# A change to a kernel

A Trainium2 kernel in raw Bass. Each change is traced through the code before it is run; then its result is given, and at the end why.

## The inputs

From the reference program:

~~~python
kernel_name = 'mk_adaln_d2_jaxref_r8_28c836'
~~~

The reference program's inputs, by name, type and shape:

~~~text
L0_attn_x: float32 [8, 256, 128]
L0_attn_w_qkv: float32 [384, 128]
L0_attn_w_gated: float32 [128, 128]
L0_attn_w_proj: float32 [128, 128]
L0_attn_gn_weight: float32 [128]
L0_attn_gn_bias: float32 [128]
L0_ffn_Wg: float32 [128, 8]
L0_ffn_W1: float32 [8, 128, 512]
L0_ffn_b1: float32 [8, 512]
L0_ffn_W2: float32 [8, 512, 128]
L0_ffn_b2: float32 [8, 128]
L0_c: float32 [8, 128]
L0_wmod: float32 [128, 768]
L1_attn_Wq: float32 [128, 128]
L1_attn_Wk: float32 [128, 128]
L1_attn_Wv: float32 [128, 128]
L1_attn_Wo: float32 [128, 128]
L1_ffn_router_w: float32 [8, 128]
L1_ffn_router_b: float32 [8]
L1_ffn_gate_w: float32 [8, 512, 128]
L1_ffn_up_w: float32 [8, 512, 128]
L1_ffn_down_w: float32 [8, 128, 512]
L1_c: float32 [8, 128]
L1_wmod: float32 [128, 768]
~~~

## The kernel

This version passes the check below. Parts that the changes do not touch are left out, as marked.

~~~python
from contextlib import ExitStack
import numpy as np
import concourse.bass as bass
from concourse import mybir
F32 = mybir.dt.float32
BF16 = mybir.dt.bfloat16
I32 = mybir.dt.int32
U32 = mybir.dt.uint32
ALU = mybir.AluOpType
ACT = mybir.ActivationFunctionType
AX_X = mybir.AxisListType.X
P = 128
NB, T, C = 8, 256, 128
H, HD = 16, 8
E, F = 8, 512
TOK = NB * T
NT = TOK // P
KT = T // P
FK = F // P
CHOICES = 2
TILES = (CHOICES * TOK + E * (P - 1)) // P
RING = 4
# ... lines 23 to 34 left out
CONST_COLS = [("ident", P), ("causal", P), ("same_head", P),
              ("head_avg", P), ("before", P), ("iota", P), ("expert_id", P), ("restart", P),
              ("quad", 4), ("den_rows", 8), ("stack_head", 1), ("steps128", 16), ("trash", TILES), ("tile_id", 32), ("pid1", 1)]
# ... lines 38 to 43 left out
def shape_constants():
# ... lines 45 to 67 left out
    put("den_rows", p[:, None] == 16 * np.arange(8)[None, :] + HD)
    put("stack_head", ((p - (P - 2 * H)) // 2)[:, None])
    put("before", p[:, None] < p[None, :])
    put("iota", p[None, :])
    put("expert_id", (p // NT)[None, :])
    put("restart", (p % NT != 0)[None, :])
    put("steps128", (P * np.arange(16))[None, :])
    put("trash", CHOICES * TOK + 1 + P * np.arange(TILES)[None, :] + p[:, None])
    put("tile_id", np.arange(2 * NT)[None, :])
    put("pid1", (p + 1)[:, None])
    return out.astype(np.float32), rotary.astype(np.float32)
def spread_rows(w):
    out = np.zeros((2, 4, 2, 16, C), w.dtype)
    out[:, :, :, 0:HD] = w.reshape(2, 2, 4, HD, C).transpose(0, 2, 1, 3, 4)
    return out.reshape(2 * P, C)
LAYER0_TOTAL = {
    **dict.fromkeys(("x_t_ps", "h_t", "v_ps", "x_mid", "out_ps", "w_out", "o_t", "h_mul",
                     "h2_ps", "h2_t", "logits_ps", "logits", "qk_ps", "var", "rstd",
                     "mix3_", "mixed_x", "v_"), NB),
    **dict.fromkeys(("stats", "mv", "xh", "h_tok", "mix1_", "mixed"), 2 * NB),
# ... lines 88 to 99 stand in the diff
def all_tiles(step):
    for n in range(TILES):
        step(n, n % RING, n // RING)
def split_layer(name):
    for at in (-1, -3):
        for base in (name[:at], name[:at - 1]):
            if base in LAYER0_TOTAL and name[at] in "01":
                return base, int(name[at]), name[at:][1:]
    return name, 0, ""
class Named(dict):
    def __init__(self, make):
        super().__init__()
# ... lines 112 to 115 left out
def at_least(eng, sem, count, base=0):
    if count > 0:
        eng.wait_ge(sem, count + base)
def cnt(b):
    return max(0, min(b + 1, NB))
def adaln_layers(nc, ins, out):
    ctx = ExitStack()
    with ctx:
        def sb(name, shape, dt=F32):
            return ctx.enter_context(nc.sbuf_tensor(name, [P] + shape, dt))
        def dram(name, shape, dt=F32):
            return nc.dram_tensor(name, shape, dt, kind="Internal").ap()
        handle = Named(lambda name: ctx.enter_context(nc.semaphore(name)))
        sem = Named(lambda name: handle["%s%s" % split_layer(name)[::2]])
        base = Named(lambda name: LAYER0_TOTAL[split_layer(name)[0]] * split_layer(name)[1]
                     if split_layer(name)[0] in LAYER0_TOTAL else 0)
# ... lines 132 to 143 left out
        tile_id_b = sb("tile_id_b", [CHOICES * NT], BF16)
# ... lines 145 to 154 left out
        b_now = sb("b_now", [RING, FK])
# ... lines 156 to 165 left out
        qk = sb("qk", [3, 2 * T])
# ... lines 167 to 195 left out
        weight = sb("weight", [CHOICES, NT])
        picked_b = sb("picked_b", [E, NT], BF16)
        tiles_before_b = sb("tiles_before_b", [E, NT], BF16)
        total_b = sb("total_b", [E], BF16)
# ... lines 200 to 203 left out
        slot = sb("slot", [CHOICES * NT])
        slot_i = sb("slot_i", [CHOICES * NT], I32)
        tile_i = sb("tile_i", [CHOICES * NT], I32)
        lane_i = sb("lane_i", [CHOICES * NT], I32)
        slot_tile = sb("slot_tile", [CHOICES * NT], BF16)
        slot_lane = sb("slot_lane", [CHOICES * NT], BF16)
        tile_exp_f = sb("tile_exp_f", [TILES])
        tile_exp = sb("tile_exp", [TILES], I32)
        ident_lo = sb("ident_lo", [TILES])
        ident_all = sb("ident_all", [TILES])
        empty = sb("empty", [TILES])
        empty_at = sb("empty_at", [TILES])
        wrap = sb("wrap", [TILES])
        src_f = sb("src_f", [TILES])
        src_row = sb("src_row", [TILES], U32)
        dst_row = sb("dst_row", [TILES], U32)
# ... lines 220 to 222 left out
        def guests(host, host_dt, layout):
# ... lines 224 to 230 left out
            for shape, dt in layout:
# ... lines 232 to 235 left out
                if len(shape) > 1:
                    names = [f"n{i}" for i in range(len(shape))]
                    v = v.rearrange(f"p ({' '.join(names)}) -> p {' '.join(names)}", **dict(zip(names, shape)))
# ... lines 239 to 248 left out
        y_mix, y_mix2, y_mix3, max_t, den_wide = guests(
            qk, F32, [([KT, C], F32)] * 3 + [([2, T], BF16), ([4, 8, 16], F32)])
# ... lines 251 to 256 left out
        w2_now, b2_now = guests(qk, F32, [([2, FK, C], F32), ([2, C], F32)])
        (y_pair,) = guests(rot, F32, [([2, CHOICES, KT, C], F32)])
        (last_pair,) = guests(stack_q[:, 0:2, :], BF16, [([CHOICES, NT, C], F32)])
        last_mix1, last_mix2, last_mix3 = guests(stack_k[:, 0:3, :], BF16, [([NT, C], F32)] * 3)
        (hot_vals,) = guests(parts, BF16, [([CHOICES * NT, 2, TILES], BF16)])
        (hot_lane,) = guests(rot, F32, [([4 * LANES, P], BF16)])
        hot_tile, ended = guests(rest, F32, [([CHOICES * NT, TILES], BF16), ([TILES, E], F32)])
        x_rows, y_rows, x_t, r_eq, r_idx, second, picked, upto = guests(
            probs, F32, [([RING, C], F32), ([RING, C], F32), ([2, P], F32)] + [([E, NT], F32)] * 5)
        B2, pick, place, place_c = guests(y_pad, F32, [([E, C], F32), ([CHOICES, E, NT], F32)] + [([E, NT], F32)] * 2)
        bank = [ctx.enter_context(nc.psum_tensor(f"bank{i}", [P, 512], F32)) for i in range(4)]
        pair = [ctx.enter_context(nc.psum_tensor(f"pair{i}", [P, 1024], F32)) for i in range(2)]
        P0, P1, P2, Y0 = bank
        HIDDEN = P1[:, :], P2[:, :]
        UP = Y0[:, :], pair[0][:, 0:512]
        Y_ROWS = pair[0][:, 512:512 + C], pair[1][:, 0:C]
# ... lines 273 to 279 stand in the diff
        block = ctx.enter_context(nc.Block())
        def exp_cells(g):
            s0, t0 = ((0, 0), (0, P), (P, P))[g % 3]
            return [(4 * (g // 3) + n, s0, t0, P) for n in range(4)]
        def is_diagonal(g):
            return g % 3 != 1
        def diagonals(b, g):
            return 8 * b + sum(is_diagonal(i) for i in range(g + 1))
        def half_bank(g):
            return pair[1][:, (g % 2) * 512:(g % 2 + 1) * 512]
        LAG = {0: dict(scores=1, back=2, route=3, last=4, logits=4), 1: dict(max_rows=2, mods=3, back=4, logits=5, last=5)}
        def stages(l, s):
            got = {"front": s, "next": s + 1} | {k: s - v for k, v in LAG[l].items()}
# ... lines 293 to 300 left out
        def _(sp):
# ... lines 302 to 318 left out
            def store_h(l, b):
                sp.wait_ge(sem[f"h_tok{l}"], base[f"h_tok{l}"] + 2 * (b + 1))
                sp.dma_start(h_d[l][b * T:(b + 1) * T, :].rearrange("(k p) c -> p k c", p=P), h_tok[:, b % 2])\
                  .then_inc(sem[f"h_stored{l}_{b % 2}"], 16)
            def store_parts(l, b):
                sp.wait_ge(sem[f"part3_{l}"], base[f"part3_{l}"] + b + 1)
                d = parts_d[l, b % 2]
                at_least(sp, sem[f"stacked{l}_{b % 2}"], 96 * (b // 2), base[f"stacked{l}_{b % 2}"])
                sp.dma_start(d.rearrange("a s d (h t) -> (d h) (a s) t", t=T),
                             parts[:, b % 2, :, :].rearrange("p a (s t) -> p (a s) t", s=2))\
                  .then_inc(sem[f"parts_out{l}_{b % 2}"], 16)
            def load_stacks(l, b):
                d = parts_d[l, b % 2]
                sp.wait_ge(sem[f"parts_out{l}_{b % 2}"], base[f"parts_out{l}_{b % 2}"] + 16 * (b // 2 + 1))
                if b == 0:
                    sp.wait_ge(sem["pv_0"], 4 * NB)
                    sp.wait_ge(sem["y_ps0"], TILES)
# ... lines 336 to 338 left out
                for k_part, n in ((0, 3), (1, 2), (2, 1)):
                    sp.dma_start(stack_q[row:row + n * HD, r, :], d[0:n, 0].rearrange("n d f -> d n f"))\
                      .then_inc(sem[f"stacked{l}_{b % 2}"], 16)
# ... lines 342 to 344 left out
                    sp.dma_start(stack_k[row:row + n * HD, r, :], k_src)\
                      .then_inc(sem[f"stacked{l}_{b % 2}"], 16)
                    row += n * HD
            def spread_heads():
                sp.wait_ge(sem["stack_heads"], 1)
                sp.wait_ge(sem["pv_0"], 4 * NB)
                sp.wait_ge(sem["y_ps0"], TILES)
                for r in range(STACKS):
                    sp.dma_start(stack_k[MAX_ROW:STACK_ROWS, r, :], stack_k[P - 2 * H:P, 0, :]).then_inc(sem["heads_spread"], 16)
            def stack_max(b):
                sp.wait_ge(sem["max_t"], b + 1)
                at_least(sp, sem["scores_exp"], SLOTS * cnt(b - STACKS))
# ... lines 357 to 371 stand in the diff
            def load_mod(l, b):
                at_least(sp, sem[f"h_tok{l}"], 2 * cnt(b - 4), base[f"h_tok{l}"])
                if b == 0:
                    sp.wait_ge(sem["mod_stored"], 16)
                    if l == 1:
                        sp.wait_ge(sem["h_tok0"], 2 * NB)
                sp.dma_start(mod_bc[:, b % 4, :].rearrange("p (k c) -> p k c", k=3),
                             mod_of(l, slice(2, 5), b).broadcast_to((P, 3, C))).then_inc(sem[f"mod_bc{b % 4}_{l}"], 16)
            def load_gb(l):
                if l == 1:
                    sp.wait_ge(sem["mix3_0"], NB)
                sp.dma_start(gb_bc[:, :, :], mod_of(l, 5, slice(0, NB)).broadcast_to((P, NB, C))).then_inc(sem[f"gb_bc{l}"], 16)
            sp.wait_ge(sem["mod_rows"], 1)
            sp.dma_start(mod_d, mod_rows[:, :]).then_inc(sem["mod_stored"], 16)
            for s in STEPS[0]:
                b = stages(0, s)
                if b["scores"] is not None:
                    load_mod(0, b["scores"])
                    if b["scores"] == 0:
                        load_gb(0)
                if b["route"] is not None:
                    store_h(0, b["route"])
            sp.wait_ge(sem["v_ps0"], NB)
            sp.dma_start(w_qk[:, :], ins["w_qk1"]).then_inc(sem["w1_in"], 16)
            sp.dma_start(w_v[:, :], ins["w_v1"]).then_inc(sem["w1_in"], 16)
# ... lines 397 to 409 stand in the diff
                    load_mod(1, b["mods"])
                if b["front"] is not None:
                    store_parts(1, b["front"])
                if b["max_rows"] is not None:
                    stack_max(b["max_rows"])
                if b["front"] is not None:
                    load_stacks(1, b["front"])
                if b["back"] is not None:
                    store_h(1, b["back"])
            load_gb(1)
            ov = out.rearrange("b (k p) c -> p b k c", p=P)
            for r in range(RING):
                sp.wait_ge(sem[f"scattered{r}_1"], base[f"scattered{r}_1"] + LAYER0_TOTAL[f"scattered{r}"])
            n = NT // LAST_LOADS
            src = ye_d[1][0:CHOICES * TOK, :].rearrange("(a h i p) c -> h p a i c", a=CHOICES, h=LAST_LOADS, p=P)
            for h in range(LAST_LOADS):
                for a in range(CHOICES):
                    sp.dma_start(last_pair[:, a, h * n:(h + 1) * n, :], src[h, :, a]).then_inc(sem[f"last_in{h}"], 16)
            for b in range(NB):
                sp.wait_ge(sem["mixed_x1"], base["mixed_x1"] + b + 1)
                sp.dma_start(ov[:, b], X[:, b * KT:(b + 1) * KT, :]).then_inc(sem["stored"], 16)
            sp.wait_ge(sem["stored"], 16 * NB)
        @block.tensor
        def _(pe):
            def transpose_x(l, b):
                pe.wait_ge(sem[f"xh{l}_0"], base[f"xh{l}_0"] + 2 * (b + 1))
                if b == 0 and l == 0:
                    pe.wait_ge(sem["consts_in"], 16)
                for k in range(KT):
                    i = pe.transpose(P0[:, k * P:(k + 1) * P], xh[:, 0, b % 2, k], const("ident"))
# ... lines 440 to 488 left out
            def keys_to_tokens(b):
# ... lines 490 to 492 left out
                pe.transpose(P1[:, 0:P], qk[:, b % 3, T:T + P], const("ident")).then_inc(sem["k_tok_ps"], 1)
# ... lines 494 to 507 left out
            def average_heads(b):
# ... lines 509 to 511 left out
                pe.matmul(P2[:, 0:2], const("head_avg"), gn_mv[:, :], start=True, stop=True).then_inc(sem["gn_avg_ps"], 1)
# ... lines 513 to 524 left out
            def transpose_h2(l, b):
                pe.wait_ge(sem[f"h_tok{l}"], base[f"h_tok{l}"] + 2 * (b + 1))
                for k in range(KT):
                    i = pe.transpose(P0[:, k * P:(k + 1) * P], h_tok[:, b % 2, k], const("ident"))
# ... lines 529 to 544 left out
            for s in STEPS[0]:
# ... lines 546 to 560 left out
                if s == 0:
                    pe.wait_ge(sem["mod_t"], 8)
                    pe.transpose(P1[:, 0:P], mod_pad[:, :], const("ident")).then_inc(sem["mod_rows_ps"], 1)
# ... lines 564 to 598 left out
            def routing(l):
                pe.wait_ge(sem[f"picked_b{l}"], base[f"picked_b{l}"] + 1)
                pe.wait_ge(sem[f"tiles_before_b{l}"], base[f"tiles_before_b{l}"] + 1)
# ... lines 602 to 604 left out
                pe.matmul(P0[:, 0:P], before_b[:, :], flat(picked_b), start=True, stop=False)
                pe.matmul(P0[:, 0:P], ones_b[:, :], flat(tiles_before_b), start=False, stop=True)\
                  .then_inc(sem[f"ranks_ps{l}"], 1)
                pe.wait_ge(sem[f"total_b{l}"], base[f"total_b{l}"] + 1)
                pe.matmul(P1[:, 0:E], ones_b[:, :], total_b[:, :], start=True, stop=True).then_inc(sem[f"counts_ps{l}"], 1)
                pe.wait_ge(sem[f"hot_vals{l}"], base[f"hot_vals{l}"] + 2)
                for n in range(CHOICES * NT):
                    pe.wait_ge(sem[f"hot_lane{l}"], base[f"hot_lane{l}"] + n + 1)
                    pe.matmul(P2[:, 0:2 * TILES], hot_lane[:, n % (4 * LANES), :], hot_vals[:, n].rearrange("p a j -> p (a j)"),
                              start=(n == 0), stop=(n == CHOICES * NT - 1)).then_inc(sem[f"slot_ps{l}"], 1)
            def expert_tiles(l):
                def transpose_rows(n, r, uses):
                    pe.wait_ge(sem[f"gathered{r}_{l}"], base[f"gathered{r}_{l}"] + 16 * (uses + 1))
                    pe.transpose(P0[:, 0:P], x_rows[:, r, :], const("ident")).then_inc(sem[f"x_t_e_ps{l}"], 1)
                def first(n, r):
# ... lines 620 to 624 left out
                    for which, (banks, done) in enumerate(((HIDDEN, f"hidden_ps{l}"), (UP, "up_ps"))[:l + 1]):
# ... lines 626 to 629 left out
                        i.then_inc(sem[done], 1)
                def second(n, r):
                    at_least(pe, sem[f"y_rows{l}"], n - 1, base[f"y_rows{l}"])
# ... lines 633 to 640 left out
                def step(n, r, uses):
                    first(n, r)
                    if exists(n + 1):
                        transpose_rows(n + 1, (r + 1) % RING, uses + (r + 1) // RING)
                    if exists(n - 1):
                        second(n - 1, (r - 1) % RING)
                transpose_rows(0, 0, 0)
                all_tiles(step)
                second(TILES - 1, (TILES - 1) % RING)
# ... lines 650 to 702 left out
            def dens_by_token(b):
                pe.wait_ge(sem["softmax_y"], b + 1)
                for k in range(4):
                    i = pe.matmul(P1[:, 8 * k:8 * k + 8], y_keep[:, b % 2, k * P:(k + 1) * P], const("den_rows"),
                                  start=True, stop=True)
                i.then_inc(sem["den_ps"], 1)
            def spread_dens(b):
                pe.wait_ge(sem["den_wide"], b + 2)
                for k in range(4):
                    i = pe.matmul(P1[:, k * P:(k + 1) * P], den_wide[:, k].rearrange("p r x -> p (r x)"), const("ident"), start=True, stop=True)
# ... lines 713 to 759 left out
        def _(ve):
            def norm_stats(l, which, b):
                tag = f"{l}_{which}"
# ... lines 763 to 768 left out
                ve.tensor_scalar(var_eps[:, which, :], mv[:, which, :, 1], EPS, None, ALU.add).then_inc(sem[f"var{tag}"], 1)
            def norm_apply(l, which, b):
                tag = f"{l}_{which}"
# ... lines 772 to 776 left out
                for k in range(KT):
                    ve.tensor_scalar(xh[:, which, b % 2, k], X[:, b * KT + k, :], mv[:, which, k, 0:1], rstd[:, which, k:k + 1],
                                     ALU.subtract, ALU.mult).then_inc(sem[f"xh{tag}"], 1)
            def read_logits(l, b):
                ve.wait_ge(sem[f"logits_ps{l}"], base[f"logits_ps{l}"] + b + 1)
                dst = logits[:, :, b * KT:(b + 1) * KT].rearrange("p e k -> p k e")
                src = (P2, P1)[l][:, 0:KT * E].rearrange("p (k e) -> p k e", e=E)
                if l == 0:
                    ve.tensor_copy(dst, src).then_inc(sem[f"logits{l}"], 1)
                else:
                    ve.tensor_tensor(dst, src, router_b[:, :].unsqueeze(1).broadcast_to((P, KT, E)), ALU.add)\
                      .then_inc(sem[f"logits{l}"], 1)
            def add_to_x(l, b):
                ve.wait_ge(sem[f"out_ps{l}"], base[f"out_ps{l}"] + b + 1)
                xs = X[:, b * KT:(b + 1) * KT, :]
                ve.tensor_tensor(xs, P1[:, 0:T].rearrange("p (k c) -> p k c", k=KT), xs, ALU.add)\
                  .then_inc(sem[f"x_mid{l}"], 1)
            def mask_scores(b, g):
# ... lines 795 to 798 left out
                ve.tensor_tensor(probs[:, 2 * (g % 2):2 * (g % 2) + 2, :].rearrange("p a (n t) -> p (a n) t", t=P),
                                 pair[g % 2][:, :].rearrange("p (n t) -> p n t", t=P),
                                 const("causal").unsqueeze(1).broadcast_to((P, 8, P)), ALU.mult).then_inc(sem["masked"], 1)
            def group_stats(b):
# ... lines 803 to 808 left out
                ve.scalar_tensor_tensor(out=gn_mv[:, 1:2], in0=gn_mv[:, 0:1], scalar=gn_mv[:, 0:1], in1=gn_mv[:, 1:2],
                                        op0=ALU.mult, op1=ALU.add).then_inc(sem["gn_sq"], 1)
            def group_var(b):
                ve.wait_ge(sem["gn_avg"], b + 1)
                ve.scalar_tensor_tensor(out=gn_ve[:, 0:1], in0=gn_avg[:, 0:1], scalar=gn_avg[:, 0:1], in1=gn_avg[:, 1:2],
                                        op0=ALU.mult, op1=ALU.subtract).then_inc(sem["gn_neg"], 1)
                ve.wait_ge(sem["gn_neg"], b + 1)
                ve.tensor_scalar(gn_ve[:, 1:2], gn_ve[:, 0:1], -1.0, EPS, ALU.mult, ALU.add).then_inc(sem["gn_var"], 1)
            def group_apply(b):
# ... lines 818 to 820 left out
                ve.tensor_tensor(gn_ab[:, 0:1], gn_rstd[:, :], gn[:, 0:1], ALU.mult).then_inc(sem["gn_a"], 1)
                ve.wait_ge(sem["gn_a"], b + 1)
                ve.scalar_tensor_tensor(out=gn_ab[:, 1:2], in0=gn_avg[:, 0:1], scalar=gn_ab[:, 0:1], in1=gn[:, 1:2],
                                        op0=ALU.mult, op1=ALU.subtract).then_inc(sem["gn_b"], 1)
                ve.wait_ge(sem["gn_b"], b + 1)
                at_least(ve, sem["o_t0"], b)
                ve.tensor_scalar(y_n[:, :], y_t[:, b % 3, :], gn_ab[:, 0:1], gn_ab[:, 1:2], ALU.mult, ALU.subtract)\
                  .then_inc(sem["y_n"], 1)
            def rotate(b):
# ... lines 830 to 833 left out
                ve.tensor_tensor(rot[:, 0], P0[:, :], rotary[:, 0], ALU.mult).then_inc(sem["rot_a"], 1)
                ve.wait_ge(sem["qks_ps"], b + 1)
                ve.tensor_tensor(rot[:, 1], P1[:, :], rotary[:, 1], ALU.mult).then_inc(sem["rot_b"], 1)
            def mask_state(b):
# ... lines 838 to 840 left out
                ve.tensor_tensor(by_quad(state[:, :]), P0[:, 0:C].rearrange("p (j q e) -> p j q e", j=4, q=4),
                                 by_quad(const("same_head")), ALU.mult).then_inc(sem["state"], 1)
# ... lines 843 to 854 left out
            ve.tensor_scalar(ready[:, :, :, 1], raw[:, :, :, 1], 1.0, None, ALU.add).then_inc(sem["mod_t"], 1)
# ... lines 856 to 862 left out
            ve.tensor_tensor(pos, pos, up, ALU.mult).then_inc(sem["mod_t"], 1)
            ve.wait_ge(sem["mod_t"], 7)
            ve.tensor_tensor(ready[:, :, :, 2], pos, low, ALU.add).then_inc(sem["mod_t"], 1)
# ... lines 866 to 901 left out
            def routing(l):
                steps = routing_steps
                def done(i):
                    i.then_inc(sem["routing"], 1)
                    steps[0] += 1
                    ve.wait_ge(sem["routing"], steps[0])
# ... lines 908 to 913 left out
                ids = const("expert_id").rearrange("p (e i) -> p e i", e=E)
                for choice, (src, top) in enumerate(((L, r_max), (second[:, :, :], r_max2))):
                    if choice == 1:
                        done(ve.scalar_tensor_tensor(out=second[:, :, :], in0=pick[:, 0], scalar=-BIG, in1=L,
                                                     op0=ALU.mult, op1=ALU.add))
                    done(ve.tensor_reduce(top[:, :], by_tile(src), AX_X, ALU.max))
                    done(ve.tensor_tensor(r_eq[:, :, :], src, over_e(top[:, :]), ALU.is_equal))
                    done(ve.scalar_tensor_tensor(out=r_idx[:, :, :], in0=r_eq[:, :, :], scalar=-64.0, in1=ids,
                                                 op0=ALU.mult, op1=ALU.add))
                    done(ve.tensor_reduce(r_min[:, :], by_tile(r_idx[:, :, :]), AX_X, ALU.min))
                    done(ve.tensor_tensor(pick[:, choice], r_idx[:, :, :], over_e(r_min[:, :]), ALU.is_equal))
                ve.tensor_tensor(gap[:, :], r_max2[:, :], r_max[:, :], ALU.subtract).then_inc(sem[f"gap{l}"], 1)
                done(ve.tensor_tensor(picked[:, :, :], pick[:, 0], pick[:, 1], ALU.add))
                ve.tensor_copy(picked_b[:, :, :], picked[:, :, :]).then_inc(sem[f"picked_b{l}"], 1)
                flat = lambda t: t[:, :, :].rearrange("p e i -> p (e i)")
                done(ve.tensor_tensor_scan(flat(upto), const("restart"), flat(picked), 0.0, ALU.mult, ALU.add))
                ve.tensor_tensor(tiles_before_b[:, :, :], upto[:, :, :], picked[:, :, :], ALU.subtract)\
                  .then_inc(sem[f"tiles_before_b{l}"], 1)
                ve.tensor_copy(total_b[:, :], upto[:, :, NT - 1]).then_inc(sem[f"total_b{l}"], 1)
                ve.wait_ge(sem[f"counts_ps{l}"], base[f"counts_ps{l}"] + 1)
                done(ve.tensor_tensor(over[:, :, :], P1[:, 0:E].unsqueeze(2).broadcast_to((P, E, 16)),
                                      const("steps128").unsqueeze(1).broadcast_to((P, E, 16)), ALU.is_gt))
                done(ve.tensor_reduce(n_tiles[:, :], over[:, :, :], AX_X, ALU.add))
                done(ve.tensor_tensor_scan(tile_end[:, :], ones[:, 0:E], n_tiles[:, :], 0.0, ALU.mult, ALU.add))
                done(ve.tensor_tensor(tile_start[:, :], tile_end[:, :], n_tiles[:, :], ALU.subtract))
                ve.wait_ge(sem[f"ranks_ps{l}"], base[f"ranks_ps{l}"] + 1)
                done(ve.scalar_tensor_tensor(out=place[:, :, :], in0=tile_start[:, :].unsqueeze(2).broadcast_to((P, E, NT)),
                                             scalar=float(P), in1=P0[:, 0:P].rearrange("p (e i) -> p e i", e=E),
                                             op0=ALU.mult, op1=ALU.add))
                for choice in range(CHOICES):
                    done(ve.tensor_tensor(place_c[:, :, :], pick[:, choice], place[:, :, :], ALU.mult))
                    done(ve.tensor_reduce(slot[:, choice * NT:(choice + 1) * NT], by_tile(place_c[:, :, :]), AX_X, ALU.add))
                done(ve.tensor_copy(slot_i[:, :], slot[:, :]))
                ve.tensor_scalar(tile_i[:, :], slot_i[:, :], 7, None, ALU.logical_shift_right).then_inc(sem[f"gap{l}"], 1)
                done(ve.tensor_scalar(lane_i[:, :], slot_i[:, :], P - 1, None, ALU.bitwise_and))
                ve.wait_ge(sem[f"gap{l}"], base[f"gap{l}"] + 2)
                ve.tensor_copy(slot_tile[:, :], tile_i[:, :]).then_inc(sem[f"gap{l}"], 1)
                done(ve.tensor_copy(slot_lane[:, :], lane_i[:, :]))
                ve.wait_ge(sem[f"gap{l}"], base[f"gap{l}"] + 3)
                i = (ve.tensor_tensor(hot_tile[:, :, :], slot_tile[:, :].unsqueeze(2).broadcast_to((P, CHOICES * NT, TILES)),
                                      iota_b[:, 0:TILES].unsqueeze(1).broadcast_to((P, CHOICES * NT, TILES)),
# ... lines 955 to 957 left out
                ve.tensor_scalar(hot_vals[:, :, 0, :], hot_tile[:, :, :], const("pid1"), None, ALU.mult)\
                  .then_inc(sem[f"hot_vals{l}"], 1)
                for n in range(0, CHOICES * NT, LANES):
                    at_least(ve, sem[f"slot_ps{l}"], n - 3 * LANES, base[f"slot_ps{l}"])
                    ve.tensor_tensor(hot_lane[:, n % (4 * LANES):n % (4 * LANES) + LANES, :],
                                     iota_b[:, :].unsqueeze(1).broadcast_to((P, LANES, P)),
                                     slot_lane[:, n:n + LANES].unsqueeze(2).broadcast_to((P, LANES, P)), ALU.is_equal)\
                      .then_inc(sem[f"hot_lane{l}"], LANES)
                done(ve.tensor_tensor(ended[:, :, :], tile_end[:, :].unsqueeze(1).broadcast_to((P, TILES, E)),
                                      const("iota")[:, 0:TILES].unsqueeze(2).broadcast_to((P, TILES, E)), ALU.is_le))
                done(ve.tensor_reduce(tile_exp_f[:, :], ended[:, :, :], AX_X, ALU.add))
                ve.tensor_scalar(tile_exp[:, :], tile_exp_f[:, :], float(E - 1), None, ALU.min).then_inc(sem[f"tile_exp{l}"], 1)
                ve.wait_ge(sem[f"slot_ps{l}"], base[f"slot_ps{l}"] + CHOICES * NT)
                done(ve.tensor_copy(ident_lo[:, :], P2[:, 0:TILES]))
                done(ve.scalar_tensor_tensor(out=ident_all[:, :], in0=P2[:, TILES:2 * TILES], scalar=float(P), in1=ident_lo[:, :],
                                             op0=ALU.mult, op1=ALU.add))
                done(ve.tensor_scalar(wrap[:, :], ident_all[:, :], TOK + 0.5, -float(TOK), ALU.is_gt, ALU.mult))
# ... lines 975 to 984 stand in the diff
                ve.tensor_tensor(weight[:, 1, :], gap_exp[:, :], weight[:, 0, :], ALU.mult).then_inc(sem[f"weights{l}"], 1)
            def expert_tiles(l):
                def copy_second(n, r):
                    e = ve.value_load(tile_exp[0:1, bass.ds(n, 1)], min_val=0, max_val=E - 1)
                    ve.tensor_copy(w2_now[:, r % 2], W2[:, bass.ds(e, 1), :, :].rearrange("p e k c -> p (e k) c"))\
                      .then_inc(sem[f"w2_now{l}"], 1)
                    if l == 0:
                        ve.tensor_copy(b2_now[:, r % 2, :], B2[:, bass.ds(e, 1), :]).then_inc(sem["w2_now0"], 1)
                def keep_rows(n, r, uses):
                    if l == 0:
                        ve.wait_ge(sem["w2_now0"], 2 * n + 2)
                    at_least(ve, sem[f"scattered{r}_{l}"], 16 * uses, base[f"scattered{r}_{l}"])
                    ve.wait_ge(sem[f"y_ps{l}"], base[f"y_ps{l}"] + n + 1)
                    if l == 0:
                        ve.tensor_tensor(y_rows[:, r, :], Y_ROWS[r % 2], b2_now[:, r % 2, :], ALU.add).then_inc(sem["y_rows0"], 1)
                    else:
                        ve.tensor_copy(y_rows[:, r, :], Y_ROWS[r % 2]).then_inc(sem["y_rows1"], 1)
                def step(n, r, uses):
                    at_least(ve, sem[f"y_ps{l}"], n - 1, base[f"y_ps{l}"])
                    if l == 0:
                        ve.wait_ge(sem["w_now0"], 2 * n + 2)
                        ve.wait_ge(sem["hidden_ps0"], n + 1)
                        for k in range(FK // 2):
                            i = ve.tensor_scalar(hid_t[:, r % 2, k * P:(k + 1) * P], HIDDEN[r % 2][:, k * P:(k + 1) * P],
                                                 b_now[:, r, k:k + 1], 0.0, ALU.add, ALU.max)
                        i.then_inc(sem["hid_t0"], 1)
                    else:
                        ve.wait_ge(sem["act_hid1"], base["act_hid1"] + n + 1)
                        ve.wait_ge(sem["up_ps"], n + 1)
                        ve.tensor_tensor(hid_t[:, r % 2, :], UP[r % 2], hid_g[:, r % 2, :], ALU.mult).then_inc(sem["hid_t1"], 1)
                    if exists(n - 1):
                        keep_rows(n - 1, (r - 1) % RING, uses - (r == 0))
                    if l == 0:
                        at_least(ve, sem["y_rows0"], n)
                    if exists(n + 1):
                        copy_second(n + 1, r + 1)
                ve.wait_ge(sem[f"tile_exp{l}"], base[f"tile_exp{l}"] + 1)
# ... lines 1022 to 1024 left out
                keep_rows(TILES - 1, (TILES - 1) % RING, (TILES - 1) // RING)
            def mix(l, b):
                for k in range(KT):
                    ve.wait_ge(sem[f"mix1_{l}"], base[f"mix1_{l}"] + 2 * b + k + 1)
                    at_least(ve, sem[f"mix3_{l}"], b, base[f"mix3_{l}"])
                    ve.scalar_tensor_tensor(out=y_mix2[:, k, :], in0=y_pair[:, b % 2, 1, k],
                                            scalar=weight[:, 1, b * KT + k:b * KT + k + 1], in1=y_mix[:, k, :],
                                            op0=ALU.mult, op1=ALU.add).then_inc(sem[f"mixed{l}"], 1)
            def mix_into_x(l, b):
                ve.wait_ge(sem[f"mix3_{l}"], base[f"mix3_{l}"] + b + 1)
                xs = X[:, b * KT:(b + 1) * KT, :]
                ve.tensor_tensor(xs, xs, y_mix3[:, :, :], ALU.add).then_inc(sem[f"mixed_x{l}"], 1)
# ... lines 1037 to 1049 left out
            def split_max(b):
# ... lines 1051 to 1053 left out
                ve.tensor_scalar(hi, row_max[:, :, :], -1.0, None, ALU.mult).then_inc(sem["max_hi"], 1)
                ve.wait_ge(sem["max_hi"], b + 1)
                ve.scalar_tensor_tensor(out=lo, in0=row_max[:, :, :], scalar=-1.0, in1=hi, op0=ALU.mult, op1=ALU.subtract)\
# ... lines 1057 to 1063 left out
                at_least(ve, sem["den_wide"], b + 1)
                ve.reciprocal(den_inv[:, :, :].rearrange("p k r -> p (k r)"), P1[:, 0:32]).then_inc(sem["den_inv"], 1)
            def divide(b):
                ve.wait_ge(sem["spread_ps"], b + 1)
                at_least(ve, sem["out_ps1"], b, base["out_ps1"])
                ve.tensor_tensor(o_wide[:, :, :].rearrange("p a t -> p (a t)"), y_keep[:, b % 2, :], P1[:, :], ALU.mult)\
# ... lines 1070 to 1112 left out
            for b in range(NB + 2):
                if b < NB:
                    for k in range(KT):
                        i = b * KT + k
                        ve.wait_ge(sem["mix1_1"], base["mix1_1"] + i + 1)
                        ve.scalar_tensor_tensor(out=last_mix2[:, i, :], in0=last_pair[:, 1, i, :], scalar=weight[:, 1, i:i + 1],
                                                in1=last_mix1[:, i, :], op0=ALU.mult, op1=ALU.add).then_inc(sem["mixed1"], 1)
                if b >= 2:
                    xs = slice((b - 2) * KT, (b - 1) * KT)
                    ve.wait_ge(sem["mix3_1"], base["mix3_1"] + b - 1)
                    ve.tensor_tensor(X[:, xs, :], X[:, xs, :], last_mix3[:, xs, :], ALU.add).then_inc(sem["mixed_x1"], 1)
        @block.scalar
        def _(act):
# ... lines 1126 to 1132 left out
            def split_heads(b):
                act.wait_ge(sem["qk0"], b + 1)
                at_least(act, sem["scores0"], 4 * cnt(b - 2))
                for j in range(4):
                    i = act.activation(q_heads[b % 2][:, j, :], qk[:, b % 3, 0:T], ACT.Copy, scale=const("quad")[:, j:j + 1])
                i.then_inc(sem["q_heads"], 1)
            def first_part(l, b):
                at_least(act, sem[f"parts_out{l}_{b % 2}"], 16 * (b // 2), base[f"parts_out{l}_{b % 2}"])
# ... lines 1141 to 1199 left out
            def expert_tiles(l):
# ... lines 1201 to 1203 left out
                def copy_first(n, r, e):
                    if l == 0:
                        act.copy(b_now[:, r, :], B1[:, bass.ds(e, 1), :].rearrange("p e k -> p (e k)")).then_inc(sem["w_now0"], 1)
                        act.copy(w_now[:, r % 2, 0, :], W1[:, bass.ds(e, 1), :].rearrange("p e f -> p (e f)"))\
                           .then_inc(sem["w_now0"], 1)
                    else:
                        act.copy(w_now[:, r % 2, 0, :], W1[:, bass.ds(e, 1), :].rearrange("p e f -> p (e f)"))\
                           .then_inc(sem["w_now1"], 1)
                        act.copy(w_now[:, r % 2, 1, :], W_up[:, bass.ds(e, 1), :].rearrange("p e f -> p (e f)"))\
                           .then_inc(sem["w_now1"], 1)
                def expert_of(n):
                    return act.value_load(tile_exp[0:1, bass.ds(n, 1)], min_val=0, max_val=E - 1)
                def step(n, r, uses):
# ... lines 1217 to 1231 left out
                    if exists(n + 2):
                        copy_first(n + 2, (r + 2) % RING, e)
                act.wait_ge(sem[f"tile_exp{l}"], base[f"tile_exp{l}"] + 1)
                act.wait_ge(sem[f"experts{l}_in"], 16 * (2 * E + 2 * (l == 0)))
                if l == 1:
                    act.wait_ge(sem["up_in"], 16 * E)
                for n in range(2):
                    copy_first(n, n, expert_of(n))
                    if n == 0:
                        keep_x_t(0, 0)
                all_tiles(step)
            def gap_exp_of(l):
# ... lines 1244 to 1250 stand in the diff
                    act.activation(y_mix[:, k, :], y_pair[:, b % 2, 0, k], ACT.Copy, scale=weight[:, 0, b * KT + k:b * KT + k + 1])\
                       .then_inc(sem[f"mix1_{l}"], 1)
            act.wait_ge(sem["scores0"], 4 * NB)
            b2 = ins["b2"].rearrange("(a e) c -> a (e c)", a=1)
            act.dma_start(B2[:, :, :].rearrange("p e c -> p (e c)"), b2.broadcast_to((P, E * C))).then_inc(sem["experts0_in"], 16)
            gap_exp_of(0)
            expert_tiles(0)
            act.wait_ge(sem["y_ps0"], TILES)
            act.wait_ge(sem["w_now0"], 2 * TILES)
            act.wait_ge(sem["w2_now0"], 2 * TILES)
            for s in STEPS[1]:
                b = stages(1, s)
# ... lines 1263 to 1297 left out
                            act.wait_ge(sem["den_wide"], 1)
                        act.copy(den_wide[:, :, :, 0:HD].rearrange("p k r x -> p (k r) x"),
                                 den_inv[:, :, :].rearrange("p k r -> p (k r)").unsqueeze(2).broadcast_to((P, 32, HD)))\
                           .then_inc(sem["den_wide"], 1)
# ... lines 1302 to 1322 left out
        def _(gp):
            def inverse_root(l, which, b):
                gp.wait_ge(sem[f"var{l}_{which}"], base[f"var{l}_{which}"] + b + 1)
                gp.tensor_tensor(rstd[:, which, :], var_eps[:, which, :], half_neg[:, :], ALU.pow)\
                  .then_inc(sem[f"rstd{l}_{which}"], 1)
            def modulate_rows(l, b):
                gp.wait_ge(sem[f"xh{l}_1"], base[f"xh{l}_1"] + 2 * (b + 1))
                gp.wait_ge(sem[f"mod_bc{b % 4}_{l}"], base[f"mod_bc{b % 4}_{l}"] + 16 * (b // 4 + 1))
                wide = lambda k: mod_bc[:, b % 4, k * C:(k + 1) * C].unsqueeze(1).broadcast_to((P, KT, C))
                at_least(gp, sem[f"h_stored{l}_{b % 2}"], 16 * (b // 2), base[f"h_stored{l}_{b % 2}"])
                at_least(gp, sem[f"h2_ps{l}"], cnt(b - 2), base[f"h2_ps{l}"])
                gp.tensor_tensor(h_tmp[:, :, :], xh[:, 1, b % 2], wide(2), ALU.mult).then_inc(sem[f"h_mul{l}"], 1)
                gp.wait_ge(sem[f"h_mul{l}"], base[f"h_mul{l}"] + b + 1)
                gp.tensor_tensor(h_tok[:, b % 2], h_tmp[:, :, :], wide(1), ALU.add).then_inc(sem[f"h_tok{l}"], 2)
            def scale_w_out(l, b):
# ... lines 1338 to 1341 left out
                gp.wait_ge(sem[f"mod_bc{b % 4}_{l}"], base[f"mod_bc{b % 4}_{l}"] + 16 * (b // 4 + 1))
                if l == 0:
                    at_least(gp, sem["out_ps0"], cnt(b - 2))
                    gp.tensor_tensor(w_out[:, b % 2, :], w_proj[:, :], mod_bc[:, b % 4, 0:C], ALU.mult).then_inc(sem["w_out0"], 1)
                else:
                    at_least(gp, sem["out_ps1"], b, base["out_ps1"])
                    gp.tensor_tensor(w_out_wide[:, :, :], w_proj_wide[:, :, :],
                                     mod_bc[:, b % 4, 0:C].unsqueeze(1).broadcast_to((P, 2, C)), ALU.mult).then_inc(sem["w_out1"], 1)
# ... lines 1350 to 1359 left out
            for dst, name in ((before_b, "before"), (iota_b, "iota"), (ident_b, "ident"), (tile_id_b, "tile_id")):
                gp.tensor_copy(dst[:, :], const(name)).then_inc(sem["bf16_consts"], 1)
# ... lines 1362 to 1365 left out
            gp.tensor_scalar(stack_k[:, 0, :].rearrange("p (h t) -> p h t", h=H),
                             const("iota")[:, 0:H].unsqueeze(2).broadcast_to((P, H, T)), const("stack_head"), None, ALU.is_equal).then_inc(sem["stack_heads"], 1)
            for s in STEPS[0]:
# ... lines 1369 to 1374 left out
                if a is not None:
# ... lines 1376 to 1378 left out
                    gp.tensor_tensor(qk[:, a % 3, :], rot[:, 0], rot[:, 1], ALU.add).then_inc(sem["qk0"], 1)
                if z is not None:
# ... lines 1381 to 1383 left out
                    gp.tensor_tensor(o_t[:, z % 2, :], y_n[:, :], sgate[:, z % 6, :], ALU.mult).then_inc(sem["o_t0"], 1)
# ... lines 1385 to 1390 left out
            def expert_tiles(l):
                def gather(n):
                    at_least(gp, sem[f"x_t_e_ps{l}"], n - RING + 1, base[f"x_t_e_ps{l}"])
                    gp.indirect_dma_start(out=x_rows[:, n % RING, :], out_offset=None, in_=h_d[l],
                                          in_offset=bass.IndirectOffsetOnAxis(ap=src_row[:, n:n + 1], axis=0))\
                      .then_inc(sem[f"gathered{n % RING}_{l}"], 16)
                def scatter(n):
                    gp.wait_ge(sem[f"y_rows{l}"], base[f"y_rows{l}"] + n + 1)
                    gp.indirect_dma_start(out=ye_d[l], out_offset=bass.IndirectOffsetOnAxis(ap=dst_row[:, n:n + 1], axis=0),
                                          in_=y_rows[:, n % RING, :], in_offset=None)\
                      .then_inc(sem[f"scattered{n % RING}_{l}"], 16)
                gp.wait_ge(sem[f"gap{l}"], base[f"gap{l}"] + 4)
                gp.tensor_tensor(hot_vals[:, :, 1, :], hot_tile[:, :, :],
                                 tile_id_b[:, :].unsqueeze(2).broadcast_to((P, CHOICES * NT, TILES)), ALU.mult)\
                  .then_inc(sem[f"hot_vals{l}"], 1)
                gp.wait_ge(sem[f"src_row{l}"], base[f"src_row{l}"] + 1)
                for r in range(2):
# ... lines 1408 to 1418 stand in the diff
                gp.wait_ge(sem[f"mixed{l}"], base[f"mixed{l}"] + 2 * (b + 1))
                at_least(gp, sem[f"mixed_x{l}"], b, base[f"mixed_x{l}"])
                gp.tensor_tensor(y_mix3[:, :, :], y_mix2[:, :, :], gb_bc[:, b, :].unsqueeze(1).broadcast_to((P, KT, C)),
                                 ALU.mult).then_inc(sem[f"mix3_{l}"], 1)
            expert_tiles(0)
            for r in range(4):
                gp.memset(v_packed[r][:, :, :], 1.0).then_inc(sem["v_ones"], 1)
            gp.memset(den_wide[:, :, :, :], 1.0).then_inc(sem["den_wide"], 1)
            gp.wait_ge(sem["v_ones"], 4)
            for r in range(4):
                gp.memset(v_packed[r].rearrange("p k (q x) -> p (k q) x", q=8)[:, :, 16:32], 0.0).then_inc(sem["v_ones"], 1)
            for s in STEPS[1]:
# ... lines 1431 to 1440 stand in the diff
                        cells = probs[:, i % 4, :].rearrange("p (n t) -> p n t", t=P)
                        gp.affine_select(out=cells, in_=cells, compare_op=ALU.is_ge, fill=0.0, base=0,
                                         pattern=[[0, 4], [1, P]], channel_multiplier=-1)\
                          .then_inc(sem["probs_causal"], 1)
                    if g == 1 and n is not None and n > 0:
                        inverse_root(1, 0, n)
                    if g == 2 and z is not None:
                        scale_w_out(1, z)
                    if g == 5 and a is not None:
                        third_part(1, a)
                    if g == 7 and 0 <= s and s + 2 < NB:
                        mix3(0, s + 2)
# ... lines 1453 to 1458 left out
            for b in range(NB):
                rows = slice(b * KT, (b + 1) * KT)
                gp.wait_ge(sem["mixed1"], base["mixed1"] + 2 * (b + 1))
                gp.tensor_tensor(last_mix3[:, rows, :], last_mix2[:, rows, :],
                                 gb_bc[:, b, :].unsqueeze(1).broadcast_to((P, KT, C)), ALU.mult).then_inc(sem["mix3_1"], 1)
# ... lines 1464 to 1501 left out
~~~

## The check

Each version is built for the chip and then run in the instruction-level simulator with its race detector on. The run must end, and the outputs must be finite and agree with the reference within bounds. A version can fail by a data race, a semaphore race, a deadlock, NaN or inf, wrong values, a read of memory that it has not written, or a refusal by the build. The simulator fills memory that was never written with NaN and refuses most reads of bytes that still belong to an earlier tile.

## Change 1, to the kernel above

~~~diff
--- before.py
+++ after.py
@@ -88,12 +88,12 @@
     **dict.fromkeys(("x_t", "x_t_e_ps", "hidden_ps", "act_hid", "hid_t", "y_ps", "y_rows"), TILES),
     "w_now": 2 * TILES, "w2_now": 2 * TILES,
     **{f"{way}{r}": 16 * ((TILES - r + RING - 1) // RING) for way in ("gathered", "scattered") for r in range(RING)},
-    **dict.fromkeys(("ranks_ps", "counts_ps", "total_b", "picked_b", "tiles_before_b", "src_row", "dst_row", "tile_exp",
+    **dict.fromkeys(("ranks_ps", "counts_ps", "total_b", "picked_b", "tiles_before_b", "src_row", "tile_exp",
                      "gap_exp", "weights"), 1),
     "gap": 4,
     "pv_": 4 * NB, "slot_ps": CHOICES * NT, "hot_lane": CHOICES * NT, "hot_vals": 2, "gb_bc": 16,
     **{f"mod_bc{r}": 16 * NB // 4 for r in range(4)},
-    "h_stored": 16 * NB // 2, "pair_in": 32 * NB // 2,
+    "h_stored": 16 * NB // 2, "pair_in": 64 * NB // 2,
 }
 def exists(n):
     return 0 <= n < TILES
@@ -273,7 +273,7 @@
         parts_d = dram("parts_d", [2, 2, PARTS, 2, HD, H * T], BF16)
         mod_d = dram("mod_d", [P, C])
         h_d = [dram(f"h_d{l}", [TOK, C]) for l in range(2)]
-        ye_d = [dram(f"ye_d{l}", [CHOICES * TOK + TILES * P, C]) for l in range(2)]
+        ye_d = [dram("ye_d0", [TILES * P, C]), dram("ye_d1", [CHOICES * TOK + TILES * P, C])]
         def const(name):
             a, b = CONST_AT[name]
             return consts[:, a:b]
@@ -357,15 +357,10 @@
                 sp.dma_start(stack_q[MAX_ROW:STACK_ROWS, b % STACKS, :].rearrange("p (h t) -> p h t", h=H),
                              max_t[0:2 * H, b % 2, :].unsqueeze(1).broadcast_to((2 * H, H, T)))\
                   .then_inc(sem[f"max_in{b % 2}"], 16)
-            def load_pair(l, b):
-                if b == 0:
-                    for r in range(RING):
-                        sp.wait_ge(sem[f"scattered{r}_{l}"],
-                                   base[f"scattered{r}_{l}"] + LAYER0_TOTAL[f"scattered{r}"])
-                at_least(sp, sem[f"mixed{l}"], 2 * cnt(b - 2), base[f"mixed{l}"])
-                src = ye_d[l][0:CHOICES * TOK, :].rearrange("(a b k p) c -> b p a k c", a=CHOICES, k=KT, p=P)[b]
-                for a in range(CHOICES):
-                    sp.dma_start(y_pair[:, b % 2, a], src[:, a]).then_inc(sem[f"pair_in{l}_{b % 2}"], 16)
+            def store_tiles():
+                for n in range(TILES):
+                    sp.wait_ge(sem["y_rows0"], n + 1)
+                    sp.dma_start(ye_d[0][n * P:(n + 1) * P, :], y_rows[:, n % RING, :]).then_inc(sem[f"scattered{n % RING}_0"], 16)
             def mod_of(l, kinds, b):
                 rows = mod_d[0:2 * 6 * NB, :].rearrange("(l k b) c -> l k b c", l=2, k=6)
                 return rows[l:l + 1, kinds, b, :]
@@ -397,13 +392,9 @@
             sp.wait_ge(sem["w_out0"], NB)
             sp.wait_ge(sem["o_t0"], NB)
             sp.dma_start(w_proj_wide[:, :, :], ins["w_proj1"].rearrange("(a p) c -> p a c", a=2)).then_inc(sem["w1_in"], 16)
+            store_tiles()
             for s in STEPS[1]:
                 b = stages(1, s)
-                if s == -1:
-                    load_pair(0, 0)
-                    load_pair(0, 1)
-                elif s + 2 < NB:
-                    load_pair(0, s + 2)
                 if s == -1:
                     spread_heads()
                 if b["mods"] is not None:
@@ -975,10 +966,11 @@
                 done(ve.scalar_tensor_tensor(out=src_f[:, :], in0=wrap[:, :], scalar=-1.0, in1=ident_all[:, :],
                                              op0=ALU.add, op1=ALU.add))
                 ve.tensor_scalar(src_row[:, :], src_f[:, :], 0.0, None, ALU.max).then_inc(sem[f"src_row{l}"], 1)
-                done(ve.tensor_scalar(empty[:, :], ident_all[:, :], 0.5, None, ALU.is_lt))
-                done(ve.tensor_tensor(empty_at[:, :], empty[:, :], const("trash"), ALU.mult))
-                ve.scalar_tensor_tensor(out=dst_row[:, :], in0=empty_at[:, :], scalar=-1.0, in1=ident_all[:, :],
-                                        op0=ALU.add, op1=ALU.add).then_inc(sem[f"dst_row{l}"], 1)
+                if l == 1:
+                    done(ve.tensor_scalar(empty[:, :], ident_all[:, :], 0.5, None, ALU.is_lt))
+                    done(ve.tensor_tensor(empty_at[:, :], empty[:, :], const("trash"), ALU.mult))
+                    ve.scalar_tensor_tensor(out=dst_row[:, :], in0=empty_at[:, :], scalar=-1.0, in1=ident_all[:, :],
+                                            op0=ALU.add, op1=ALU.add).then_inc(sem[f"dst_row{l}"], 1)
                 ve.wait_ge(sem[f"gap_exp{l}"], base[f"gap_exp{l}"] + 1)
                 done(ve.tensor_scalar(gap_den[:, :], gap_exp[:, :], 1.0, None, ALU.add))
                 done(ve.reciprocal(weight[:, 0, :], gap_den[:, :]))
@@ -1244,7 +1236,7 @@
                 act.wait_ge(sem[f"gap{l}"], base[f"gap{l}"] + 1)
                 act.activation(gap_exp[:, :], gap[:, :], ACT.Exp).then_inc(sem[f"gap_exp{l}"], 1)
             def mix1(l, b):
-                act.wait_ge(sem[f"pair_in{l}_{b % 2}"], base[f"pair_in{l}_{b % 2}"] + 32 * (b // 2 + 1))
+                act.wait_ge(sem[f"pair_in{l}_{b % 2}"], base[f"pair_in{l}_{b % 2}"] + 64 * (b // 2 + 1))
                 act.wait_ge(sem[f"weights{l}"], base[f"weights{l}"] + 1)
                 for k in range(KT):
                     at_least(act, sem[f"mixed{l}"], 2 * (b - 1) + k + 1, base[f"mixed{l}"])
@@ -1408,11 +1400,23 @@
                     gp.wait_ge(sem[f"h_stored{l}_{r}"], base[f"h_stored{l}_{r}"] + 16 * (NB // 2))
                 for n in range(RING):
                     gather(n)
-                gp.wait_ge(sem[f"dst_row{l}"], base[f"dst_row{l}"] + 1)
+                if l == 1:
+                    gp.wait_ge(sem["dst_row1"], base["dst_row1"] + 1)
                 for n in range(TILES):
                     if n + RING < TILES:
                         gather(n + RING)
-                    scatter(n)
+                    if l == 1:
+                        scatter(n)
+            def gather_pair(b, i):
+                a, k = i // KT, i % KT
+                if b == 0 and i == 0:
+                    for r in range(RING):
+                        gp.wait_ge(sem[f"scattered{r}_0"], LAYER0_TOTAL[f"scattered{r}"])
+                at_least(gp, sem["mixed0"], 2 * cnt(b - 2))
+                gp.indirect_dma_start(out=y_pair[:, b % 2, a, k], out_offset=None, in_=ye_d[0],
+                                      in_offset=bass.IndirectOffsetOnAxis(
+                                          ap=slot_i[:, a * NT + b * KT + k:a * NT + b * KT + k + 1], axis=0))\
+                  .then_inc(sem[f"pair_in0_{b % 2}"], 16)
             def mix3(l, b):
                 if b == 0:
                     gp.wait_ge(sem[f"gb_bc{l}"], base[f"gb_bc{l}"] + 16)
@@ -1431,10 +1435,15 @@
                 b = stages(1, s)
                 a, z, n = b["front"], b["back"], b["next"]
                 if s == -1:
+                    for c in range(2):
+                        for i in range(CHOICES * KT):
+                            gather_pair(c, i)
                     mix3(0, 0)
                     inverse_root(1, 0, 0)
                     mix3(0, 1)
                 for g in range(SLOTS):
+                    if g < CHOICES * KT and 0 <= s and s + 2 < NB:
+                        gather_pair(s + 2, g)
                     w, i = group_at(s, g, EXP_LEAD)
                     if w is not None and is_diagonal(i):
                         gp.wait_ge(sem["exped"], SLOTS * w + i + 1)
~~~

### Trace

1. Hunks in order.
 - `LAYER0_TOTAL`: "dst_row" leaves the dict (its layer-1 base becomes 0), and "pair_in" goes from 32 to 64 per two batches.
 - `ye_d[0]` shrinks to `[TILES * P, C]`, which is 4992 rows; `ye_d[1]` is unchanged.
 - `load_pair` (SP) is removed. `store_tiles` (SP) is added: it reads the `y_rows` ring, writes `ye_d[0]` and increments `scattered{r}_0`.
 - SP calls `store_tiles()` before `STEPS[1]`, and the `load_pair` calls go.
 - Vector: `empty`, `empty_at` and `dst_row` are computed for l == 1 only.
 - `mix1` waits for 64 per use of `pair_in`.
 - GpSimd: the `dst_row` wait and `scatter(n)` run for l == 1 only. `gather_pair` reads `slot_i` and `ye_d[0]`, and writes `y_pair`.
 - GpSimd `STEPS[1]`: 8 gathers at s == -1, then four per step in g = 0..3.

2. Totals. TILES = (4096 + 8*127) // 128 = 39. A `dst_row` base of 0 is right, since layer 0 never increments it and layer 1 waits for 1. `pair_in0_{b%2}` receives 4 gathers * 16 = 64 per batch. For b = 0 `mix1` waits for 64, for b = 2 it waits for 128, and for b = 6 for 256, which is 64 * NB // 2. The counts close.

3. Does a row of `ye_d[0]` match `slot_i`? `place` is `tile_start * 128 + rank`, with rank counted by the strict `before` matrix plus earlier tiles. `slot` selects it through `pick`. Tile n, lane j is slot 128n + j, and `store_tiles` writes rows n*128 to (n+1)*128 from partitions 0..127. The column `a * NT + b * KT + k` is token b*256 + k*128 + p, the same token as in the removed rearrange of `ye_d`. The largest slot is below 39 * 128 = 4992, so it is in bounds, and all 39 tiles are written, so no row is unwritten. The values close.

4. Is `slot_i` visible to GpSimd before the gathers? It is written under `done(...)`, and Vector waits before it issues the instructions that raise `gap0` further. GpSimd waits for `gap{l}` >= 4 in `expert_tiles(0)`. That line closes it. Can two gathers of one buffer fill the count early? `mix1` waits for the full total of everything issued so far: the batch b+2 gathers are issued only after `mixed0` >= 2 * cnt(b), here for b+2 = 2 `2 * cnt(0)` = 2, which follows `mix1` of batch 0. This closes too.

5. Does SP reach `store_tiles` in time? `keep_rows` for tile 4 waits for `scattered0_0` >= 16. SP stores tile 0 once `y_rows0` >= 1, after waits on `w_out0` and `o_t0`, which belong to layer-0 attention. SP previously blocked at this same place on all of `scattered`, so nothing it issues later could have been needed by layer 0. Ring trip: tile 38 uses slot 2 with uses = 9, and waits for 144, which is tiles 2, 6, ..., 34. The totals are 160, 160, 160, 144 for r = 0..3, as in `LAYER0_TOTAL`. The ring closes.

6. Is `y_rows` protected after the last store? `gather_pair(0, 0)` waits for all four `scattered{r}_0` totals before it issues, and `mix1(0, 0)` on ScalarE needs `pair_in0_0`. The path from the stores to `mix1` therefore exists as before. Where the first later write into `probs` sits relative to `mix1` is in left-out lines, so that part is not settled.

7. What did the removed layer-0 `scatter(n)` carry with it? Its first line is `gp.wait_ge(sem[f"y_rows{l}"], base[f"y_rows{l}"] + n + 1)`. For n = 38 it made GpSimd wait for `y_rows0` >= 39, meaning every tile had been kept. In the new layer 0 the loop only calls `gather(n + RING)`. The last is `gather(38)` at n = 34, with `at_least(gp, sem["x_t_e_ps0"], 35)`. For n = 35..38 nothing is issued and nothing is waited for.

8. How far has layer 0 come at `x_t_e_ps0` = 35? `transpose_rows(34, ...)` is issued inside PE step 33, before `second(32)`. Tiles 33 to 38 may still lack their second matmul, and Vector has yet to run `keep_rows` for them.

9. What does GpSimd do next? The printed lines follow directly on `expert_tiles(0)`: four `gp.memset(v_packed[r][:, :, :], 1.0)`, then `gp.memset(den_wide[:, :, :, :], 1.0)`. No wait stands between them. The question is whether `den_wide` shares bytes with anything live in layer 0.

10. `qk` is `[3, 2 * T]` F32, 1536 * 4 = 6144 bytes per partition. Its guests in the first layout are three `[KT, C]` of 1024 bytes, `max_t` of 1024 bytes and `den_wide` `[4, 8, 16]` F32 of 2048 bytes: 3072 + 1024 + 2048 = 6144. The second layout is `w2_now` `[2, FK, C]` F32 at 4096 bytes and `b2_now` `[2, C]` at 1024 bytes, together 5120. The packing lines of `guests` are left out, but 2048 + 5120 = 7168 exceeds 6144, so an overlap exists wherever they are put. Packed in order, `den_wide` is bytes 4096..6143 and `b2_now` is 4096..5119: all of `b2_now` is hit.

11. Who uses `b2_now` then? `copy_second` writes `b2_now[:, r % 2, :]` for tiles up to 38. `keep_rows` reads it in `ve.tensor_tensor(y_rows[:, r, :], Y_ROWS[r % 2], b2_now[:, r % 2, :], ALU.add)`, up to `y_rows0` = 39. GpSimd knows only `x_t_e_ps0` >= 35. The semaphore from Vector that covered this, `y_rows0`, is no longer waited on by GpSimd before the memset. The Trainium skill's big-picture page says engines run in parallel and synchronize only through semaphores. The write of 1.0 and Vector's last writes and reads of `b2_now` are therefore unordered.

12. Could another edge order it? The memset needs `y_rows0` or an equivalent before it. The waits on `scattered` sit in `gather_pair`, inside `STEPS[1]`, after the memsets. GpSimd issues nothing else in between that waits on Vector. `v_ones` >= 4 comes after the `den_wide` memset and counts GpSimd's own work. The suspicion holds.

13. Remaining places. `v_packed` may also alias a layer-0 buffer, but its declaration is left out. The `scattered{r}` semaphores are now raised by SP in layer 0 and GpSimd in layer 1. GpSimd waits for the full layer-0 total before layer 1, so the counts do not mix. An I32 offset in place of U32 shows no conflict in the printed lines.

14. Weighing. Addresses, counts and the ring hold. The removed `scatter` took with it the only wait keeping the `den_wide` memset behind layer 0's experts. The missing order exists on every schedule, and a race detector should report it before any output comparison. Wrong bias values would be the consequence if it were not caught. The forecast is a data race over the bytes of `qk` shared by `den_wide` and `b2_now`.

Verdict before the run: it fails with a data race (chance of passing: 4 in 100).

### Result

The version failed with a data race.

~~~text
RaceCondition: Single-core race (core 0)
WRITE(qk) without proper synchronization with prior op WRITE(qk) which is DVE instruction #477, but this WRITE is only synchronized with DVE instructions through #469.
Prior Instruction I-6309 : DVE TensorCopy out=[dt.float32@qk_set+1152:[[1536, 128], [1, 128]]] in=[dt.float32@y_pad_set:R[DVE_tmp_6314][[2048, 128], [1, 128]]]  update:S[w2_now]++1
Current Instruction I-11430 :  PL Memset out=[dt.float32@qk_set+1024:[[1536, 128], [1, 512]]] mode=Const constant=1065353216  update:S[den_wide]++1
~~~

## Trying a fix

Steps 7 to 12 found it. DVE #477 is `copy_second` writing `b2_now[:, 1]` at `qk` element 1152; I-11430 is the `den_wide` memset over elements 1024 to 1535. GpSimd knew DVE only through #469. A wait for all `y_rows0` must precede the memsets, where `scatter(38)` used to supply it.

~~~diff
--- before.py
+++ after.py
@@ -1426,4 +1426,5 @@
                                  ALU.mult).then_inc(sem[f"mix3_{l}"], 1)
             expert_tiles(0)
+            gp.wait_ge(sem["y_rows0"], TILES)
             for r in range(4):
                 gp.memset(v_packed[r][:, :, :], 1.0).then_inc(sem["v_ones"], 1)
~~~

The count of 39 comes from `keep_rows(38)`, after the last copy into and the last read of `b2_now`, so both `v_packed` and `den_wide` memsets follow layer 0's experts. Vector needs the stores by SP and, from GpSimd, only work already issued, so no cycle arises. The remaining risk is a later fault in the gathers, in the `scattered` semaphores now raised from two queues, or in an order that SP's removed waits carried in left-out lines. Chance of passing: 80 in 100.

The patched version stopped with an error in the simulator.

~~~text
RuntimeError: Attempt to update semaphore #122 scattered0 in software dma but it must start at 0 and instead its value is 160
~~~

### A second try, on top of the first

The run shows the `den_wide` race gone and a second fault of the change that it hid. Semaphore #122 `scattered0` holds 160 when a software DMA first raises it. `split_layer` maps `scattered0_0` and `scattered0_1` to that one handle. `store_tiles` raises it ten times by 16 from SP, a hardware queue, and layer 1's `scatter` then raises it from GpSimd, which must find 0. Before the change GpSimd raised it in both layers. The line at fault is the store's increment on the shared handle. Taking "scattered" out of `LAYER0_TOTAL` gives each layer its own handle and layer 1 a base of 0. The two totals read from there equal those of "gathered". `pair_in` needs nothing: GpSimd alone raises its layer-0 handles.

~~~diff
--- before.py
+++ after.py
@@ -88,5 +88,5 @@
     **dict.fromkeys(("x_t", "x_t_e_ps", "hidden_ps", "act_hid", "hid_t", "y_ps", "y_rows"), TILES),
     "w_now": 2 * TILES, "w2_now": 2 * TILES,
-    **{f"{way}{r}": 16 * ((TILES - r + RING - 1) // RING) for way in ("gathered", "scattered") for r in range(RING)},
+    **{f"gathered{r}": 16 * ((TILES - r + RING - 1) // RING) for r in range(RING)},
     **dict.fromkeys(("ranks_ps", "counts_ps", "total_b", "picked_b", "tiles_before_b", "src_row", "tile_exp",
                      "gap_exp", "weights"), 1),
@@ -411,5 +411,5 @@
             ov = out.rearrange("b (k p) c -> p b k c", p=P)
             for r in range(RING):
-                sp.wait_ge(sem[f"scattered{r}_1"], base[f"scattered{r}_1"] + LAYER0_TOTAL[f"scattered{r}"])
+                sp.wait_ge(sem[f"scattered{r}_1"], LAYER0_TOTAL[f"gathered{r}"])
             n = NT // LAST_LOADS
             src = ye_d[1][0:CHOICES * TOK, :].rearrange("(a h i p) c -> h p a i c", a=CHOICES, h=LAST_LOADS, p=P)
@@ -1412,5 +1412,5 @@
                 if b == 0 and i == 0:
                     for r in range(RING):
-                        gp.wait_ge(sem[f"scattered{r}_0"], LAYER0_TOTAL[f"scattered{r}"])
+                        gp.wait_ge(sem[f"scattered{r}_0"], LAYER0_TOTAL[f"gathered{r}"])
                 at_least(gp, sem["mixed0"], 2 * cnt(b - 2))
                 gp.indirect_dma_start(out=y_pair[:, b % 2, a, k], out_offset=None, in_=ye_d[0],
~~~

Layer 0 counts SP's stores to 160, 160, 160 and 144; layer 1 counts GpSimd's scatters from 0 to the same totals, and `keep_rows` follows since its base becomes 0. Four semaphores are added, which should fit. The risks are a left-out line that reads a `scattered` total from the dict, and a fault in layer 1 that this stop hid. The printed orders look complete, so a pass is likely. Chance of passing: 82 in 100.

The patched version passed the check.

The patched version passes: both stops are gone. Both patches cure their faults, and the change keeps its stores and gathers. Given up are four more semaphores and any overlap of the memsets with layer 0's last tiles. Only the `den_wide` memset was shown to need the wait; whether the `v_packed` memsets do rests on left-out lines. The second patch's handles were not tested alone, and nothing was run on a chip.

## Why change 1 failed

The rule that decides the race comes from the Trainium skill's big-picture page: engines run in parallel and synchronize only through semaphores. Before the change, layer 0's `scatter(38)` held GpSimd until every tile's rows were kept, so the memsets came after the last use of `b2_now`.

The second fault has its own rule. The Trainium skill's DMA page puts it widely, as a semaphore for DMA that is dedicated and must be 0 at its first DMA use; by the simulator's message it is that a software DMA's semaphore must start at 0. The simulator applied it at GpSimd's first software DMA on a handle that SP's DMAs had already raised. Before the change, GpSimd's own scatters were the first to raise that handle, from 0, and layer 1 went on from there with a base.

With the first fault left in, a chip could put 1.0 in the bias of late tiles, or let a late copy spoil the ones in `den_wide`. Which of these happens was not run, nor what a chip does with the shared semaphore.

The trace in hindsight. The forecast was right about the first stop; steps 7 and 9 to 12 decided it and hold. Step 8 is right about tiles 33 to 38 but leaves out one tile: `transpose_rows(34, ...)` precedes `second(32)`, so tile 32 may lack its second matmul too. Step 10 left the packing open, and the addresses in the message confirm the in-order one.

The trace missed the second fault. Step 13 saw that SP and GpSimd raise `scattered{r}` in different layers and passed it because "the counts do not mix". The counts were indeed in order, but a software DMA's semaphore has to start at 0. The doubts of steps 6 and 13, on the first later write into `probs` and on what `v_packed` shares, rest on left-out lines; the patched version's pass shows no race there, with the wait placed before all the memsets.

To carry over. When a DMA step is moved from one engine's queue to another, list the waits that leave with it, and check what the old engine writes next, above all into buffers that share bytes with ones still in use. Give the moved DMA its own semaphore where the old engine's software DMAs still use the first one.
